# A change to a kernel

A Trainium2 kernel in raw Bass. Each change is traced through the code before it is run; then its result is given, and at the end why.

## The inputs

From the reference program:

~~~python
kernel_name = 'mk_adj_resnorm_d2_adj_128_08a8eb'
_drawn_inputs = setup_inputs
def setup_inputs(seed: int = 0):
    np.random.seed(seed)
    _w = jnp.asarray
    def _rec_inputs():
        import jax
        import jax.numpy as jnp
        _gk = jax.random.key(seed)
        x = -0.000929 + 1 * jax.random.normal(jax.random.fold_in(_gk, 1), (2708, 128), jnp.float32)
        _w = (1.0 + jnp.arange(2708, dtype=jnp.float32)) ** -0.5
        _w = _w / _w.mean()
        _pij = jnp.clip(0.00590842 * _w[:, None] * _w[None, :], 0.0, 1.0)
        _a = jax.random.uniform(jax.random.fold_in(_gk, 2), (2708, 2708)) < _pij
        _af = _a.astype(jnp.float32)
        adj = _af
        return x, adj
    x, adj = _rec_inputs()
    def _L0_gnn_setup():
        import jax, jax.numpy as jnp
        import numpy as np
        N, D = (8192, 128)
        EDGE_PROB = 0.005
        COS_EPS = 1e-08
        key = jax.random.key(seed)
        kx, ka = jax.random.split(key)
        x = jax.random.normal(kx, (N, D), dtype=jnp.float32)
        adj = (jax.random.uniform(ka, (N, N)) < EDGE_PROB).astype(jnp.float32)
        return {'t': jnp.float32(0.0), 'x': x, 'adj': adj, 'alpha': jnp.float32(0.5), 'beta': jnp.float32(1.0)}
    _L0_gnn_all = _L0_gnn_setup()
    _L0_gnn_in = {k: v for k, v in _L0_gnn_all.items() if k in ('t', 'alpha', 'beta', )}
    del _L0_gnn_all
    def _L1_gnn_setup():
        import jax, jax.numpy as jnp
        import numpy as np
        N_NODE = 4096
        N_FEA_IN = 128
        N_FEA_OUT = 128
        key = jax.random.key(seed)
        k_x, k_a, k_w, k_att = jax.random.split(key, 4)
        stdv_w = 1.0 / np.sqrt(N_FEA_OUT)
        stdv_a = 1.0 / np.sqrt(2 * N_FEA_OUT)
        X = jax.random.normal(k_x, (N_NODE, N_FEA_IN), dtype=jnp.float32)
        A = jax.random.uniform(k_a, (N_NODE, N_NODE), dtype=jnp.float32)
        W = jax.random.uniform(k_w, (N_FEA_IN, N_FEA_OUT), minval=-stdv_w, maxval=stdv_w, dtype=jnp.float32)
        a = jax.random.uniform(k_att, (1, 2 * N_FEA_OUT), minval=-stdv_a, maxval=stdv_a, dtype=jnp.float32)
        return {'X': X, 'A': A, 'W': W, 'a': a}
    _L1_gnn_all = _L1_gnn_setup()
    _L1_gnn_in = {k: v for k, v in _L1_gnn_all.items() if k in ('W', 'a', )}
    del _L1_gnn_all
    return {
        "x": x,
        "adj": adj,
        "L0_gnn_t": _L0_gnn_in["t"],
        "L0_gnn_alpha": _L0_gnn_in["alpha"],
        "L0_gnn_beta": _L0_gnn_in["beta"],
        "L1_gnn_W": _L1_gnn_in["W"],
        "L1_gnn_a": _L1_gnn_in["a"],
    }
def setup_inputs(seed=0):
    import zlib
    import numpy as np
    out = dict(_drawn_inputs(seed))
    spreads = {}
    factors = {}
    for name, (base, spread) in spreads.items():
        noise = np.random.default_rng([zlib.crc32(name.encode()), seed]).standard_normal(out[name].shape)
        drawn = base * np.exp(spread * noise) if base else spread * noise
        out[name] = jnp.asarray(drawn.astype(out[name].dtype))
    for name, factor in factors.items():
        out[name] = (out[name] * factor).astype(out[name].dtype)
    return out
~~~

## The kernel

This version passes the check below. Parts that the changes do not touch are left out, as marked.

~~~python
from contextlib import ExitStack
import concourse.bass as bass
from concourse import mybir
P = 128
N = 2708
T = 22
NP = T * P
D = 128
LAST = N - (T - 1) * P
CH = [(c * 452, min(452, N - c * 452)) for c in range(6)]
NC = len(CH)
GRP = [(g * 4, min(4, T - g * 4)) for g in range(6)]
PAIR = [(2 * g, 2) for g in range(T // 2)]
SL = [(0, 6), (6, 6), (12, 6), (18, 4)]
UNITS = [(jt, c) for jt in range(T) for c in range(NC)]
NU = len(UNITS)
XS = 1024.0
SLOPE = 0.01
R1N = 11264
DEG = 456
EARLY = 11
HB = 5
RW = 452
LN_EXP_SET = 6
WN = 2
DS = WN + 1
EMPTY = -2.0 ** 30
MAGIC = 1.5 * 2.0 ** 23
NV5 = 5
TINY = 2.0 ** -64
EMAX = 80.0
NB = 4 * T
LOROWS = 96
BETA_PLAIN = 16.0
LN_EPS = 1e-5
COS_EPS = 1e-8
ALU = mybir.AluOpType
ACT = mybir.ActivationFunctionType
AX = mybir.AxisListType
# ... lines 40 to 45 left out
class Waiting:
    def __init__(self, eng):
        self.eng = eng
        self.met = {}
    def wait_ge(self, sem, value):
        if value > self.met.get(id(sem), 0):
            self.met[id(sem)] = value
            self.eng.wait_ge(sem, value)
    def covered(self):
        return dict(self.met)
    def only(self, met):
        self.met = dict(met)
class Chain:
    def __init__(self, sem):
        self.sem = sem
        self.n = 0
    def step(self, ins):
        self.n += 1
        ins.then_inc(self.sem, 1)
        return self.n
def rows_of(t):
    return P if t < T - 1 else LAST
def adj_resnorm2_kernel(nc, x, adjT, alpha, beta, W, a, rowk, out):
    with ExitStack() as ctx:
        def sb(name, shape, dt=F32):
            return ctx.enter_context(nc.sbuf_tensor(name, shape, dt))
        def sem(name):
            return ctx.enter_context(nc.semaphore(name))
        AT = sb("AT", [P, T, NP], FP8)
        AW = sb("AW", [P, 3, WN, N], FP8)
        FR = sb("FR", [P, 4256])
        EM = sb("EM", [P, T * D // 2])
        R1 = sb("R1", [P, R1N])
        X = sb("X", [P, NP])
        AO = sb("AO", [P, NP])
        XN = sb("XN", [P, NP])
        Wt = sb("Wt", [P, D])
        ident = sb("ident", [P, P])
        ac = sb("ac", [P, 2])[:, :]
        sm = sb("sm", [P, 22])
        st = sb("st", [P, 13, T])
        flag = sb("flag", [1, 1], I32)
        ln = sb("ln", [P, 24])
        ring = sb("ring", [P, 6, RW])
        TL = sb("TL", [P, 2 * RW])
        hb = ring[:, 0:HB, 0:D]
        U = sb("U", [P, P], BF16)
        ones = sb("ones", [P, 1], BF16)
        both = sb("both", [P, P])[:, :]
        iota = sb("iota", [P, P], BF16)
        idx = sb("idx", [P, 4, T], U32)
        kc = sb("kc", [P, 5 + T])
        tab_part, is_u, e_cap, slot0, no_node = (kc[:, q:q + 1] for q in range(5))
        own_tile = kc[:, 5:5 + T]
        win = sb("win", [1, 2 * T + 1], I32)
        RF = ring[:, :, :].rearrange("p s w -> p (s w)")
# ... lines 102 to 108 left out
        PSALL = ctx.enter_context(nc.psum_tensor("PSALL", [P, 8, 512], F32))
# ... lines 110 to 114 left out
        AOT = R1[:, NP:2 * NP]
        ES = R1[:, 2 * NP:3 * NP]
# ... lines 117 to 121 left out
        XWs = X3
# ... lines 123 to 132 left out
        Rw = FR[:, 3378:3378 + WN * T].rearrange("p (q t) -> p q t", q=WN)
        r01w = FR[:, 3422:3422 + WN * T].rearrange("p (q t) -> p q t", q=WN)
# ... lines 135 to 153 left out
        NDEN = T + 2 * DS
        den_f = R1[:, DEN0:DEN0 + T * P]
        den_f3 = den_f.rearrange("p (t j) -> p t j", t=T)
        den_w = R1[:, DEN0:DEN0 + NDEN * P].rearrange("p (t j) -> p t j", t=NDEN)
        den_h = R1[:, DEN0:DEN0 + NDEN * P].bitcast(BF16).rearrange("p (t j c) -> p t j c", t=NDEN, c=2)
        RB1 = DEN0 + NDEN * P
        erb = R1[:, RB1:RB1 + N]
        emptied = EM[:, :].bitcast(BF16)
        sums = [FR[0:NB, q * RW:(q + 1) * RW] for q in range(3)]
        tab = R1[:, RB1 + N:RB1 + N + N // 2].bitcast(BF16)
        rest = RB1 + N + N // 2
        cb3 = cb.rearrange("p (t j) -> p t j", t=T)
        pairs = [RF[:, 0:2 * RW], RF[:, 2 * RW:4 * RW], FR[:, 1408:1408 + 2 * RW], RF[:, 4 * RW:6 * RW]]
        NZ = 4
        tL = [R1[:, rest:rest + 2 * RW], TL[:, :]]
        XWh = X[:, :].bitcast(BF16).rearrange("p (t d c) -> p t d c", t=T, c=2)
        YT = R1[:, 0:NP]
        xpY = R1[:, 2 * NP:3 * NP].bitcast(FP16).rearrange("p (t c d) -> p t c d", t=T, c=2)
        bcol, sig, eal, mone = sm[:, 0:1], sm[:, 1:2], sm[:, 2:3], sm[:, 3:4]
        braw, araw = sm[:, 4:5], sm[:, 5:6]
        half, mhalf = sm[:, 7:8], sm[:, 8:9]
        tiny = sm[:, 9:10]
        onec, colsum = sm[:, 15:16], sm[:, 11:12]
        pm, top = sm[:, 16:17], sm[0:1, 17:18]
        up_x, down_x, up_y, down_y = (sm[:, q:q + 1] for q in range(18, 22))
# ... lines 179 to 211 left out
        s_vals, s_ohl, s_perm = ([sem(f"{n}{k}") for k in "rc"] for n in ("s_vals", "s_ohl", "s_perm"))
        s_both, s_padr, s_lexp, s_thr, s_sU, s_eU, s_wU, s_whi, s_w88, s_blocks = (
            sem(n) for n in ("s_both", "s_padr", "s_lexp", "s_thr", "s_sU", "s_eU", "s_wU", "s_whi", "s_w88", "s_blocks"))
        s_cball, s_cbc, s_mask, s_count, s_win, s_tabs, s_pick, s_ebias, s_tabh, s_tab = (
            sem(n) for n in ("s_cball", "s_cbc", "s_mask", "s_count", "s_win", "s_tabs", "s_pick", "s_ebias",
                             "s_tabh", "s_tab"))
        s_denz, s_dene, s_denb = sem("s_denz"), sem("s_dene"), sem("s_denb")
        s_num, s_ln, s_sub, s_att1, s_alo, s_y, s_xws = (
            sem(n) for n in ("s_num", "s_ln", "s_sub", "s_att1", "s_alo", "s_y", "s_xws"))
# ... lines 221 to 225 left out
        ATd = nc.dram_tensor("ATd", (NP, N // 2), BF16, kind="Internal").ap()
        XWd = nc.dram_tensor("XWd", (NP, D), F32, kind="Internal").ap()
# ... lines 228 to 230 left out
        V, S, G, TE = nc.vector, nc.scalar, nc.gpsimd, nc.tensor
        CONST, ID_OK, PC_OK = 14, 2, 4
        SMALL = [(Wt[:, :], W), (ac, a), (kc[:, :], rowk),
                 (braw, beta.broadcast_to([P, 1])), (araw, alpha.broadcast_to([P, 1]))]
        W_IN = 16 * len(SMALL)
        TAIL = 4
# ... lines 237 to 240 left out
        STEPS = [(kind, t) for t in range(T - 5) for kind in range(2)]
        STEPS += [(kind, t) for kind in (1, 0) for t in range(T - 5, T)]
        STEP = {s: n for n, s in enumerate(STEPS)}
        KEY = [(rcb[:, 0, :], srow), (rcb[:, 1, :], scol)]
        def less_no(n):
            return sum(1 + (t > 0) for _, t in STEPS[:n])
        def wide_of(v):
            (c0, _), (c1, w1) = CH[2 * (v % 3)], CH[2 * (v % 3) + 1]
            return c0, c1 + w1 - c0
        def z_of(v):
            return pairs[v % NZ][:, 0:wide_of(v)[1]]
        def halves_of(v):
            both = z_of(v).bitcast(BF16).rearrange("p (n c) -> p n c", c=2)
            return both[:, :, 1], both[:, :, 0]
        NV = NU // 2
        LAG = 3
        WIN = 5
        FIRST = 4
        out_bank = [(it + 6) % 8 for it in range(T)]
        OBANK, CBANK, EBANK = (6, 4), (2, 3, 4, 5, 0, 1), (4, 5, 7, 4, 5, 7)
        CORDER = (4, 5, 0, 1, 2, 3)
        def moments(it):
            at = 12 + 3 * (it % 4)
            return ln[0:rows_of(it), at:at + 1], ln[0:rows_of(it), at + 1:at + 2], ln[0:rows_of(it), at + 2:at + 3]
# ... lines 265 to 288 left out
        def _(eng):
            gp = Waiting(eng)
            def load_AT(t):
                G.dma_start(AT[:, t, 0:N], adjT[t * P:(t + 1) * P, :]).then_inc(s_AT[t], 16)
# ... lines 293 to 355 left out
            for it in range(T):
# ... lines 357 to 369 left out
                gp.wait_ge(s_rstd, 2 * it + 2)
                G.tensor_scalar(AO3[0:m, it, :], hc[0:m, s, :], mean, rstd, ALU.subtract, ALU.mult).then_inc(s_x1, 1)
            gp.wait_ge(s_xw, len(PAIR))
            gp.wait_ge(s_rc, len(PAIR))
# ... lines 374 to 381 left out
            gp.wait_ge(s_ao, 12)
            def fetch_xw(t):
                G.indirect_dma_start(out=XWs[:, t, :], out_offset=None, in_=XWd,
                                     in_offset=bass.IndirectOffsetOnAxis(ap=idx[:, 1, t:t + 1], axis=0)
                                     ).then_inc(s_AT[t], 16)
            def fetch_rows(jt):
                gp.wait_ge(s_idxw, 1 if jt < FIRST else 2)
                if jt >= 3:
                    gp.wait_ge(s_num, 6 * (jt - 2))
                for q in range(WN):
                    G.indirect_dma_start(out=AW2[:, jt % 3, q, :], out_offset=None, in_=ATd,
                                         in_offset=bass.IndirectOffsetOnAxis(ap=idxw[:, q, jt:jt + 1], axis=0)
                                         ).then_inc(s_AW[jt % 3], 16)
            def split_xw(t):
                gp.wait_ge(s_ohl[0], T)
                gp.wait_ge(s_perm[0], 1)
                gp.wait_ge(s_AT[t], 32)
                if t:
                    gp.wait_ge(s_xws, 3 * t)
                G.tensor_copy(iota[:, :], XWs[:, t, :]).then_inc(s_xws, 1)
                gp.wait_ge(s_xws, 3 * t + 1)
                G.tensor_tensor(XWh[:, t, :, 0], XWs[:, t, :], iota[:, :], ALU.subtract).then_inc(s_xws, 1)
                gp.wait_ge(s_xws, 3 * t + 2)
                G.tensor_copy(XWh[:, t, :, 1], iota[:, :]).then_inc(s_xws, 1)
            gp.wait_ge(s_ATd, 32)
            gp.wait_ge(s_idxc, 1)
            for t in range(6):
                fetch_xw(t)
            for jt in range(2):
                fetch_rows(jt)
            for t in range(2):
                split_xw(t)
            for jt in range(2, T):
                if jt + 4 < T:
                    fetch_xw(jt + 4)
                split_xw(jt)
                fetch_rows(jt)
            gp.wait_ge(s_y, NV)
            gp.wait_ge(s_sub, NV)
            G.memset(YT[:, N:NP], 0.0).then_inc(s_pad, 1)
            for it in range(T):
                m = rows_of(it)
                h = hb[0:m, it % HB, :]
                mean, var, rstd = moments(it)
                gp.wait_ge(s_tail1, TAIL * it + 4)
                G.tensor_scalar(rstd, var, LN_EPS, None, ALU.add).then_inc(s_rstd1, 1)
                gp.wait_ge(s_rstd1, 2 * it + 1)
                G.tensor_tensor(rstd, rstd, mhalf[0:m, :], ALU.pow).then_inc(s_rstd1, 1)
                gp.wait_ge(s_rstd1, 2 * it + 2)
                G.tensor_scalar(h, h, mean, rstd, ALU.subtract, ALU.mult).then_inc(s_fin, 1)
        @block.scalar
        def _(eng):
# ... lines 434 to 445 left out
            av.wait_ge(s_w, W_IN)
            S.activation(eal, araw, ACT.Exp, scale=-1.0).then_inc(s_ealpha, 1)
            def attention(shifted):
                for u, (jt, c) in enumerate(UNITS):
# ... lines 450 to 452 left out
                    if shifted:
                        S.activation(z, z, ACT.Exp).then_inc(s_exp, 1)
                    else:
                        av.wait_ge(s_bcol, 1)
                        S.activation(z, z, ACT.Exp, scale=bcol[0:rows, :]).then_inc(s_exp, 1)
                    av.wait_ge(s_exp, 2 * u + 1)
                    if u >= 6:
# ... lines 460 to 517 left out
            def row_sum(kind, t):
                rows, m = rows_of(t), STEP[kind, t]
                av.wait_ge(s_less, less_no(m + 1))
                av.wait_ge(s_rkset, 1)
                av.wait_ge(s_rowsum, m)
                S.activation(Cb[3][0:rows, 0:(t + 1) * P], Cb[m % 3][0:rows, 0:(t + 1) * P], ACT.Copy,
                             accum_out=racc[kind][0:rows, t:t + 1]).then_inc(s_rowsum, 1)
# ... lines 525 to 539 left out
            av.wait_ge(s_padr, 1)
            S.activation(l_w, srow, ACT.Exp, scale=SLOPE).then_inc(s_lexp, 1)
            av.wait_ge(s_lexp, 1)
            S.activation(lhl[:, 0, :], l_w, ACT.Copy).then_inc(s_lexp, 1)
            row_sum(0, T - 3)
            def spread_out(n):
                t0, nb = GRP[CORDER[n]]
                av.wait_ge(s_cball, n + 1)
                S.activation(cb[:, t0 * P:(t0 + nb) * P], PSALL[:, CBANK[CORDER[n]], 0:nb * P], ACT.Copy).then_inc(s_cbc, 1)
            av.wait_ge(s_sU, 1)
            S.activation(sU, sU, ACT.Exp).then_inc(s_eU, 1)
            spread_out(0)
            spread_out(1)
# ... lines 553 to 559 left out
            def den_exp(jt, wide):
                if not wide:
                    av.wait_ge(s_win, WIN)
                    reg["wide"] = eng.value_load(win[0:1, T + jt:T + jt + 1], min_val=0, max_val=1)
                met = av.covered()
                with eng.If(reg["wide"] == wide):
                    av.wait_ge(s_denz, 3 * (jt + 1))
                    s = T + jt % 2 * DS
                    part = den_w[:, 0:T, :] if wide else den_w[:, s:s + DS, :]
                    S.activation(part, part, ACT.Exp).then_inc(s_dene, 1)
                av.only(met)
            def sums_out(c):
                c0, w = CH[c]
                av.wait_ge(s_blocks, c + 1)
                if c >= 3:
                    av.wait_ge(s_sel, c - 2)
                S.activation(sums[c % 3][:, 0:w], PSALL[0:NB, c, 0:w], ACT.Copy).then_inc(s_sums, 1)
            def table_high(c):
                c0, w = CH[c]
                av.wait_ge(s_sel, c + 1)
                S.activation(tab[:, c0:c0 + w], PSALL[:, c, 0:w], ACT.Copy).then_inc(s_tabh, 1)
# ... lines 581 to 585 left out
            sums_out(3)
            den_exp(0, 0)
            den_exp(0, 1)
            table_high(2)
            def attention_exp(v):
                av.wait_ge(s_c99, 1)
                av.wait_ge(s_sub, v + 1)
                S.activation(z_of(v), z_of(v), ACT.Exp, bias=c99[:, v // 3:v // 3 + 1]).then_inc(s_att1, 1)
            def den_exp_small(jt):
                av.wait_ge(s_denz, 3 * (jt + 1))
                s = T + jt % 2 * DS
                S.activation(den_w[:, s:s + DS, :], den_w[:, s:s + DS, :], ACT.Exp).then_inc(s_dene, 1)
            def layer1(general):
                for v in range(NV):
                    jt, cp = v // 3, v % 3
                    for q in range(2):
                        av.wait_ge(s_num, 2 * v + q + 1)
                        if v >= 2:
                            av.wait_ge(s_sub, v - 1)
                        av.wait_ge(s_const, CONST)
                        S.activation(tL[v % 2][:, q * RW:(q + 1) * RW], PSALL[:, 6 + q, 0:RW], ACT.Ln, bias=tiny).then_inc(s_ln, 1)
                    if v == 0:
                        table_high(3)
                        sums_out(4)
                    if v:
                        attention_exp(v - 1)
                    if general:
                        if cp == 1 and jt + 1 < T:
                            den_exp(jt + 1, 0)
                        if cp == 2 and jt + 1 < T:
                            den_exp(jt + 1, 1)
                    elif cp == 1 and jt + 1 < T:
                        den_exp_small(jt + 1)
                    if v == 1:
                        sums_out(5)
                        table_high(4)
                        table_high(5)
                    if v == 6:
                        S.activation(erb, rb[:, 0:N], ACT.Exp, scale=SLOPE / (1.0 - SLOPE)).then_inc(s_erb, 1)
                attention_exp(NV - 1)
            reg["any"] = eng.value_load(win[0:1, 2 * T:2 * T + 1], min_val=0, max_val=1)
# ... lines 627 to 639 left out
        def _(eng):
            dv = Waiting(eng)
            own = Chain(s_dve)
            def scale_of(n, source, factor, up, down):
                dv.wait_ge(s_scale, 2 * n + 1)
                k = own.step(V.tensor_reduce(top, source[0], AX.X, ALU.max))
                dv.wait_ge(own.sem, k)
                V.tensor_scalar(top, top, 1e-30, None, ALU.max).then_inc(s_top, 1)
                dv.wait_ge(s_scale, 2 * n + 2)
                k = own.step(V.tensor_scalar(down, source[1], factor * 2.0 ** -14, None, ALU.mult))
                dv.wait_ge(own.sem, k)
                V.reciprocal(up, down).then_inc(s_up, 1)
# ... lines 652 to 659 left out
            def split_low(g):
                t0, nb = GRP[g]
                sl = slice(t0 * P, (t0 + nb) * P)
                dv.wait_ge(s_xnh, g + 1)
                V.tensor_tensor(xnl[:, sl], PSALL[:, g % 2, 0:nb * P], xnh[:, sl], ALU.subtract).then_inc(s_xnl, 1)
# ... lines 665 to 772 left out
            def split2(src, dst, up, step):
                V.tensor_scalar(dst[:, :, 0, :], src, up, None, ALU.mult).then_inc(s_xp, 1)
                dv.wait_ge(s_xp, step)
                V.scalar_tensor_tensor(dst[:, :, 1, :], src, up, dst[:, :, 0, :], ALU.mult, ALU.subtract).then_inc(s_xp, 1)
# ... lines 777 to 807 left out
            def norm_in(h, it, sem_, base_):
                m, s = rows_of(it), 6 * (it % 2)
                at = 12 + 3 * (it % 4)
                V.bn_stats(ln[0:m, s:s + 6], h).then_inc(sem_, 1)
                dv.wait_ge(sem_, base_ + 1)
                V.bn_aggr(ln[0:m, at:at + 2], ln[0:m, s:s + 6]).then_inc(sem_, 1)
            def attention_rows(g):
                t0, nb = GRP[g]
                sl = AO3[:, t0:t0 + nb, :]
                dv.wait_ge(s_aoT, g + 1)
                dv.wait_ge(s_dve2, rs_ok)
                V.tensor_tensor(sl, PSALL[:, 6 + g % 2, 0:nb * P].rearrange("p (b d) -> p b d", b=nb),
                                rrs[:, t0:t0 + nb].unsqueeze(2).broadcast_to([P, nb, D]), ALU.mult).then_inc(s_ao, 1)
                dv.wait_ge(s_ao, 2 * g + 1)
                dv.wait_ge(s_xs, 4)
                V.tensor_tensor(sl, sl, X3[:, t0:t0 + nb, :], ALU.subtract).then_inc(s_ao, 1)
# ... lines 824 to 860 left out
            def hots(kind):
                dv.wait_ge(s_iota, 2)
                for t in range(T):
                    V.tensor_scalar(ohl[:, t, :], iota[:, :], wk[:, 3, t:t + 1], None,
                                    ALU.is_equal).then_inc(s_ohl[kind], 1)
            def places(kind):
                V.tensor_scalar(rhs[:, :, 0, :], ohh, pcol, None, ALU.mult).then_inc(s_vals[kind], 1)
                V.tensor_tensor(rhs[:, :, 1, :], ohh, base.unsqueeze(2).broadcast_to([P, T, T]),
                                ALU.mult).then_inc(s_vals[kind], 1)
            def thirds(kind):
                val, f = KEY[kind][1], wk[:, 4, :]
                k = own.step(V.tensor_copy(parts[:, 0, :], val))
                dv.wait_ge(s_dve2, k)
                k = own.step(V.tensor_tensor(f, val, parts[:, 0, :], ALU.subtract))
                dv.wait_ge(s_dve2, k)
                k = own.step(V.tensor_copy(parts[:, 1, :], f))
                dv.wait_ge(s_dve2, k)
                return own.step(V.tensor_tensor(parts[:, 2, :], f, parts[:, 1, :], ALU.subtract))
            def valued(kind, k):
                dv.wait_ge(s_dve2, k)
                for q in range(3):
                    V.tensor_tensor(rhs[:, :, 2 + q, :], ohh, parts[:, q, :].unsqueeze(2).broadcast_to([P, T, T]),
                                    ALU.mult).then_inc(s_vals[kind], 1)
            def in_order(kind, dst):
                ps = PSALL[:, OBANK[kind], 0:NV5 * T].rearrange("p (q t) -> p q t", q=NV5)
                dv.wait_ge(s_perm[kind], 1)
                k = own.step(V.tensor_copy(wk[:, 1, :], ps[:, 2, :]))
                dv.wait_ge(s_dve2, k)
                k = own.step(V.tensor_tensor(wk[:, 1, :], wk[:, 1, :], ps[:, 3, :], ALU.add))
                dv.wait_ge(s_dve2, k)
                return V.tensor_tensor(dst, wk[:, 1, :], ps[:, 4, :], ALU.add)
            def place(kind):
                ps = PSALL[:, OBANK[kind], 0:NV5 * T].rearrange("p (q t) -> p q t", q=NV5)
                dv.wait_ge(s_perm[kind], 1)
                k = own.step(V.tensor_copy(wk[:, 5, :], ps[:, 0, :]))
                dv.wait_ge(s_dve2, k)
                return wk[:, 5, :], ps[:, 1, :]
# ... lines 898 to 944 left out
            def per_node(row):
                return row.unsqueeze(2).broadcast_to([P, T, T])
            def per_tile(row):
                return row.unsqueeze(1).broadcast_to([P, T, T])
# ... lines 949 to 970 left out
            k = own.step(V.tensor_scalar(first_col, first_col, MAGIC, None, ALU.add))
            dv.wait_ge(s_win, 1)
            V.tensor_tensor(nf, nf, n_above, ALU.subtract).then_inc(s_win, 1)
            dv.wait_ge(s_dve2, k)
            first_ok = own.step(V.tensor_scalar(first_col, first_col, -MAGIC, float(P), ALU.add, ALU.mult))
            dv.wait_ge(s_win, 2)
            k = own.step(V.tensor_scalar(kind_, nf, P + 0.5, None, ALU.is_gt))
            V.tensor_scalar(widef, nf, WN * P + 0.5, None, ALU.is_gt).then_inc(s_win, 1)
            dv.wait_ge(s_win, 3)
            dv.wait_ge(s_dve2, k)
            V.tensor_tensor(kind_, kind_, widef, ALU.add).then_inc(s_win, 1)
            k = own.step(V.tensor_reduce(any_wide, widef, AX.X, ALU.max))
            dv.wait_ge(s_win, 4)
            dv.wait_ge(s_dve2, k)
            V.tensor_copy(win[0:1, :], FR[0:1, 3840 + T:3841 + 3 * T]).then_inc(s_win, 1)
            V.memset(tabs[:, 0, 1, T - 1:T], 0.0).then_inc(s_tabs, 1)
            V.memset(tabs[:, 1, 1, T - 1:T], EMPTY).then_inc(s_tabs, 1)
            def without_empty(c):
                c0, w = CH[c]
                dv.wait_ge(s_emptymm, c + 1)
                V.scalar_tensor_tensor(rb[:, c0:c0 + w], rb[:, c0:c0 + w], 1.0 - SLOPE, PSALL[:, EBANK[c], 0:w],
                                       ALU.mult, ALU.add).then_inc(s_rbm, 1)
# ... lines 993 to 1008 left out
            def window_rows(j0, j1, done):
                J = j1 - j0
                parts_ = prod[:, 0:4 * J * T].rearrange("p (k j b) -> p k j b", k=4, j=J)
                k = own.step(V.tensor_tensor(parts_, oh[:, j0:j1, :].unsqueeze(1).broadcast_to([P, 4, J, T]),
                                             tabs[:, :, :, :].rearrange("p v q t -> p (v q) t").unsqueeze(2).broadcast_to([P, 4, J, T]),
                                             ALU.mult))
                dv.wait_ge(s_dve2, k)
                k = own.step(V.tensor_reduce(picked[:, :, j0:j1], parts_, AX.X, ALU.add))
                dv.wait_ge(s_dve2, k)
                V.tensor_scalar(idxw[:, :, j0:j1], picked[:, 0:2, j0:j1], float(N), None, ALU.add).then_inc(s_idxw, 1)
                k = own.step(V.tensor_tensor(outside[:, :, j0:j1], picked[:, 2:4, j0:j1],
                                             above_all[:, j0:j1].unsqueeze(1).broadcast_to([P, WN, J]), ALU.is_gt))
                dv.wait_ge(s_dve2, k)
                V.scalar_tensor_tensor(Rw[:, :, j0:j1], outside[:, :, j0:j1], EMPTY, picked[:, 2:4, j0:j1],
                                       ALU.mult, ALU.add).then_inc(s_pick, 1)
                dv.wait_ge(s_pick, done - 1)
                V.tensor_scalar(r01w[:, :, j0:j1], Rw[:, :, j0:j1], SLOPE, None, ALU.mult).then_inc(s_pick, 1)
            where = {}
            def small_scores(jt):
                s = T + jt % 2 * DS
                if jt >= 2:
                    dv.wait_ge(s_num, 6 * (jt - 1))
                dv.wait_ge(s_pick, 2 if jt < FIRST else 4)
                V.tensor_scalar(den_w[:, s, :], cb3[:, jt, :], e_bias[:, jt:jt + 1], e_cap, ALU.add, ALU.min).then_inc(s_denz, 1)
                for q in range(WN):
                    V.tensor_scalar(den_w[:, s + 1 + q, :], cb3[:, jt, :], Rw[:, q, jt:jt + 1], r01w[:, q, jt:jt + 1],
                                    ALU.add, ALU.max).then_inc(s_denz, 1)
            def small_halves(jt):
                s = T + jt % 2 * DS
                dv.wait_ge(s_dene, jt + 1)
                V.tensor_tensor(den_h[:, s + 1:s + DS, :, 0], den_w[:, s + 1:s + DS, :], den_h[:, s + 1:s + DS, :, 1],
                                ALU.subtract).then_inc(s_denb, 1)
                V.tensor_tensor(den_h[LOROWS:P, s, :, 1], den_w[LOROWS:P, s, :], den_h[LOROWS:P, s, :, 1],
                                ALU.subtract).then_inc(s_denb, 1)
            def den_scores(jt):
                dv.wait_ge(s_win, WIN)
                dv.wait_ge(s_pick, 2 if jt < FIRST else 4)
                dv.wait_ge(s_ebias, 1)
                dv.wait_ge(s_cbc, 6)
                where["wide"] = eng.value_load(win[0:1, T + jt:T + jt + 1], min_val=0, max_val=1)
                met = dv.covered()
                with eng.If(where["wide"] == 0):
                    small_scores(jt)
                dv.only(met)
            def den_halves(jt):
                met = dv.covered()
                with eng.If(where["wide"] == 0):
                    small_halves(jt)
                dv.only(met)
            def den_all(jt):
                met = dv.covered()
                with eng.If(where["wide"] == 1):
                    if jt:
                        dv.wait_ge(s_num, 6 * jt)
                    dv.wait_ge(s_cbc, 6)
                    dv.wait_ge(s_padr, 2)
                    V.tensor_tensor(den_f3, cb3[:, jt, :].unsqueeze(1).broadcast_to([P, T, P]),
                                    srow.unsqueeze(2).broadcast_to([P, T, P]), ALU.add).then_inc(s_denz, 1)
                    dv.wait_ge(s_denz, 3 * jt + 1)
                    V.tensor_tensor(den_f3, den_f3, r01n.unsqueeze(2).broadcast_to([P, T, P]), ALU.max).then_inc(s_denz, 2)
                    dv.wait_ge(s_dene, jt + 1)
                    V.tensor_tensor(den_h[:, 0:T, :, 0], den_f3, den_h[:, 0:T, :, 1], ALU.subtract).then_inc(s_denb, 2)
                dv.only(met)
            def table(c):
                c0, w = CH[c]
                dv.wait_ge(s_tabh, c + 1)
                V.scalar_tensor_tensor(tab[:, c0:c0 + w], tab[:, c0:c0 + w], tab_part, PSALL[:, c, 0:w],
                                       ALU.mult, ALU.add).then_inc(s_tab, 1)
# ... lines 1077 to 1084 left out
            def attention_scores(v):
                c0, w = wide_of(v)
                dv.wait_ge(s_negc, 1)
                dv.wait_ge(s_rbm, 6)
                dv.wait_ge(s_ln, 2 * v + 2)
                if v >= NZ:
                    dv.wait_ge(s_y, v - NZ + 1)
                V.scalar_tensor_tensor(z_of(v), rb[:, c0:c0 + w], negc[:, v // 3:v // 3 + 1], tL[v % 2][:, 0:w],
                                       ALU.max, ALU.subtract).then_inc(s_sub, 1)
            def attention_low(v):
                high, lower = halves_of(v)
                dv.wait_ge(s_att1, v + 1)
                V.tensor_tensor(lower, z_of(v), high, ALU.subtract).then_inc(s_alo, 1)
            def layer1(general):
                for v in range(NV):
                    jt, cp = v // 3, v % 3
                    attention_scores(v)
                    if v:
                        attention_low(v - 1)
                    if jt + 1 < T:
                        if general:
                            if cp == 0:
                                den_scores(jt + 1)
                            if cp == 1:
                                den_halves(jt + 1)
                            if cp == 2:
                                den_all(jt + 1)
                        else:
                            if cp == 0:
                                small_scores(jt + 1)
                            if cp == 1:
                                small_halves(jt + 1)
                    if v == 0:
                        table(3)
                        window_rows(FIRST, T, 4)
                    if v == 1:
                        table(4)
                        table(5)
                attention_low(NV - 1)
            table(2)
            where["any"] = eng.value_load(win[0:1, 2 * T:2 * T + 1], min_val=0, max_val=1)
# ... lines 1126 to 1135 left out
            for p in range(3):
                c0, w = wide_of(p)
                w1 = CH[2 * p + 1][1]
                dv.wait_ge(s_y, NV - 3 + p + 1)
                if w == 2 * RW:
                    V.tensor_tensor(YT[:, c0:c0 + w].rearrange("p (q w) -> p q w", q=2), PSALL[:, 2 * p:2 * p + 2, 0:RW],
# ... lines 1142 to 1151 left out
            dv.wait_ge(s_dve2, k)
            V.scalar_tensor_tensor(pm, up_y, -1.0, down_y, ALU.mult, ALU.max).then_inc(s_pm, 1)
            scale_of(1, (PSALL[0:1, 6, 0:P], PSALL[:, 6, 0:1]), 1.0, up_y, down_y)
            dv.wait_ge(s_up, 2)
            for g, (t0, nb) in enumerate(GRP):
                dv.wait_ge(s_yhi, g + 1)
                V.scalar_tensor_tensor(xpY[:, t0:t0 + nb, 1, :], PSALL[:, g, 0:nb * P].rearrange("p (b d) -> p b d", b=nb), up_y,
                                       xpY[:, t0:t0 + nb, 0, :], ALU.mult, ALU.subtract).then_inc(s_ylo, 1)
            for it in range(T):
                m = rows_of(it)
# ... lines 1162 to 1174 left out
        def _(eng):
            pe = Waiting(eng)
            def scale_of(n, bank):
                pe.wait_ge(s_pm, n + 1)
                pe.wait_ge(s_const, ID_OK)
                TE.transpose(PSALL[0:1, bank, 0:P], pm, ident[:, :]).then_inc(s_scale, 1)
                pe.wait_ge(s_top, n + 1)
                pe.wait_ge(s_const, CONST)
                TE.matmul(PSALL[:, bank, 0:1], orow, top, start=True, stop=True).then_inc(s_scale, 1)
# ... lines 1184 to 1196 left out
            def logits(jt, c, b):
                rows, (c0, w) = rows_of(jt), CH[c]
                pe.wait_ge(s_xnl, 6)
                for k, (lh, rh) in enumerate(((xnh, xnh), (xnh, xnl), (xnl, xnh))):
                    m = TE.matmul(PSALL[0:rows, b, 0:w], lh[:, jt * P:jt * P + rows], rh[:, c0:c0 + w],
                                  start=(k == 0), stop=(k == 2))
                return m
# ... lines 1204 to 1260 left out
            def spread(it):
                for k, (t0, nt) in enumerate(SL):
                    pe.wait_ge(s_xp, 3 * (k + 1))
                    for jt in range(t0, t0 + nt):
                        ins = TE.matmul(PSALL[:, it % 4, 0:2 * D], AT[:, jt, it * P:(it + 1) * P], xp[:, jt, :, :].rearrange("p c d -> p (c d)"),
                                        start=(jt == 0), stop=(jt == T - 1))
                ins.then_inc(s_spread, 1)
# ... lines 1268 to 1299 left out
            def col_sums(kind, t):
                rows, m = rows_of(t), STEP[kind, t]
                pe.wait_ge(s_less, less_no(m + 1))
                if t == 0:
                    pe.wait_ge(s_rs, 2)
                    pe.wait_ge(s_ao, 9)
                    TE.matmul(PSALL[:, 6 - kind, 0:T], U[0:1, :], U[0:1, 0:T], start=True, stop=False)
                for b in range(t + 1):
                    ins = TE.matmul(PSALL[:, 6 - kind, b:b + 1], Cb[m % 3][0:rows, b * P:(b + 1) * P],
                                    ones[0:rows, :], start=False, stop=(t == T - 1 and b == t))
                ins.then_inc(s_rkmm, 1)
# ... lines 1311 to 1354 left out
            def ordered(kind):
                pe.wait_ge(s_vals[kind], 5)
                for t in range(T):
                    pe.wait_ge(s_ohl[kind], t + 1)
                    ins = TE.matmul(PSALL[:, OBANK[kind], 0:NV5 * T], ohl[:, t, :],
                                    rhs[:, t, :, :].rearrange("p q b -> p (q b)"),
                                    start=(t == 0), stop=(t == T - 1))
                ins.then_inc(s_perm[kind], 1)
            def block_sums(c):
                c0, w = CH[c]
                pe.wait_ge(s_w88, 3)
                pe.wait_ge(s_idxc, 1)
                pe.wait_ge(s_cbc, c + 1)
                if c >= 4:
                    pe.wait_ge(s_rbm, c)
                for t in range(T):
                    m = TE.matmul(PSALL[0:NB, c, 0:w], w88[:, t, :], AT[:, t, c0:c0 + w], start=(t == 0), stop=(t == T - 1))
                m.then_inc(s_blocks, 1)
            def spread_c(g):
                t0, nb = GRP[g]
                pe.wait_ge(s_c99, 1)
                pe.wait_ge(s_idxc, 1)
                for q in range(nb):
                    m = TE.matmul(PSALL[:, CBANK[g], q * P:(q + 1) * P], c99[:, t0 + q:t0 + q + 1].broadcast_to([P, P]),
                                  ident[:, :], start=True, stop=True)
                m.then_inc(s_cball, 1)
            def empties(c):
                c0, w = CH[c]
                pe.wait_ge(s_wE, 3 + T)
                pe.wait_ge(s_gset, 5)
                pe.wait_ge(s_cbc, 6)
                pe.wait_ge(s_win, 2)
                if c >= 3:
                    pe.wait_ge(s_rbm, c - 2)
                TE.matmul(PSALL[:, EBANK[c], 0:w], onesb, emptied[:, c0:c0 + w], start=True, stop=True).then_inc(s_emptymm, 1)
            def both_parts(c):
                c0, w = CH[c]
                pe.wait_ge(s_sums, c + 1)
                pe.wait_ge(s_both, 4)
                TE.matmul(PSALL[:, c, 0:w], both[0:NB, :], sums[c % 3][:, 0:w], start=True, stop=True).then_inc(s_sel, 1)
# ... lines 1395 to 1399 left out
            pe.wait_ge(s_ncs, 1)
            TE.matmul(PSALL[:, 7, 0:T - 1], lasts[:, 0, :], ncs[:, 0:T - 1], start=True, stop=True).then_inc(s_ends, 1)
            TE.matmul(PSALL[:, 7, T - 1:T], lasts[:, 1, :], ncs[:, T - 1:T], start=True, stop=True).then_inc(s_ends, 1)
            TE.matmul(PSALL[:, 7, T:2 * T], selr, ncs, start=True, stop=True).then_inc(s_ends, 1)
            for g in CORDER:
                spread_c(g)
# ... lines 1406 to 1424 left out
            reg, kinds = {}, {}
            def small_sums(v, tiles):
                jt, s = v // 3, T + v // 3 % 2 * DS
                for h in range(2):
                    b, (c0, w) = 6 + h, CH[2 * (v % 3) + h]
                    if v and 0 in tiles:
                        pe.wait_ge(s_ln, 2 * v - 1 + h)
                    for q in tiles:
                        for part in (1, 0):
                            TE.matmul(PSALL[:, b, 0:w], den_h[:, s + 1 + q, :, part], AW[:, jt % 3, q, c0:c0 + w],
                                      start=(q == 0 and part == 1), stop=False)
            def table_sums(v):
                s = T + v // 3 % 2 * DS
                for h in range(2):
                    b, (c0, w) = 6 + h, CH[2 * (v % 3) + h]
                    TE.matmul(PSALL[:, b, 0:w], den_h[:, s, :, 1], tab[:, c0:c0 + w], start=False, stop=True).then_inc(s_num, 1)
            def wide_sums(v):
                for h in range(2):
                    b, (c0, w) = 6 + h, CH[2 * (v % 3) + h]
                    if v:
                        pe.wait_ge(s_ln, 2 * v - 1 + h)
                    for t in range(T):
                        for part in (1, 0):
                            m = TE.matmul(PSALL[:, b, 0:w], den_h[:, t, :, part], AT[:, t, c0:c0 + w],
                                          start=(t == 0 and part == 1), stop=(t == T - 1 and part == 0))
                    m.then_inc(s_num, 1)
            def num(v, general):
                jt = v // 3
                if v % 3 == 0:
                    kinds[jt] = eng.value_load(win[0:1, jt:jt + 1], min_val=0, max_val=2)
                pe.wait_ge(s_denb, 2 * (jt + 1))
                pe.wait_ge(s_AW[jt % 3], 16 * WN * (jt // 3 + 1))
                pe.wait_ge(s_rbm, NC)
                pe.wait_ge(s_tab, min(2 * v + 2, NC))
                if general:
                    met = pe.covered()
                    with eng.If(kinds[jt] == 2):
                        wide_sums(v)
                    pe.only(met)
                    with eng.If(kinds[jt] == 1):
                        small_sums(v, (0, 1))
                        table_sums(v)
                    pe.only(met)
                    with eng.If(kinds[jt] == 0):
                        small_sums(v, (0,))
                        table_sums(v)
                    pe.only(met)
                else:
                    small_sums(v, (0,))
                    met = pe.covered()
                    with eng.If(kinds[jt] == 1):
                        small_sums(v, (1,))
                    pe.only(met)
                    table_sums(v)
            def xw_product(p):
                jt, high, lower = p // 3, *halves_of(p)
                pe.wait_ge(s_alo, p + 1)
                pe.wait_ge(s_xws, 3 * (jt + 1))
                for q in range(2):
                    c = 2 * (p % 3) + q
                    part_of = slice(q * RW, q * RW + CH[c][1])
                    for k, (part, att) in enumerate(((1, high), (1, lower), (0, high))):
                        m = TE.matmul(PSALL[:, c, 0:CH[c][1]], XWh[:, jt, :, part], att[:, part_of],
                                      start=(jt == 0 and k == 0), stop=(jt == T - 1 and k == 2))
                m.then_inc(s_y, 1)
            def layer1(general):
                for v in range(NV + LAG):
                    if v == 2:
                        both_parts(5)
                    if v < NV:
                        num(v, general)
                    if v == 0:
                        both_parts(3)
                        block_sums(4)
                    if v == 1:
                        block_sums(5)
                        both_parts(4)
                    if v >= LAG:
                        xw_product(v - LAG)
            pe.wait_ge(s_win, WIN)
            reg["any"] = eng.value_load(win[0:1, 2 * T:2 * T + 1], min_val=0, max_val=1)
            met = pe.covered()
# ... lines 1507 to 1512 left out
            for g, (t0, nb) in enumerate(GRP):
                pe.wait_ge(s_YTd, min(NC, ((t0 + nb) * P - 1) // CH[0][1] + 1))
                if g == 5:
                    pe.wait_ge(s_pad, 2)
# ... lines 1517 to 1520 left out
            def output(it, jt):
                return TE.matmul(PSALL[:, out_bank[it], 0:2 * D], AT[:, jt, it * P:(it + 1) * P], xpY[:, jt, :, :].rearrange("p c d -> p (c d)"),
                                 start=(jt == 0), stop=(jt == T - 1))
# ... lines 1524 to 1536 left out
def kernel(x, adj, L0_gnn_t, L0_gnn_alpha, L0_gnn_beta, L1_gnn_W, L1_gnn_a):
# ... lines 1538 to 1544 left out
    at = np.zeros((NP, N), adj.dtype)
# ... lines 1546 to 1561 left out
    args = [nc.dram_tensor(f"in_{k}", v.shape, mybir.dt.from_np(v.dtype), kind="ExternalInput").ap()
            for k, v in arrays.items()]
    args.append(nc.dram_tensor("out_0", (N, D), F32, kind="ExternalOutput").ap())
# ... lines 1565 to 1568 left out
~~~

## The check

Each version is built for the chip and then run in the instruction-level simulator with its race detector on. The run must end, and the outputs must be finite and agree with the reference within bounds. A version can fail by a data race, a semaphore race, a deadlock, NaN or inf, wrong values, a read of memory that it has not written, or a refusal by the build. The simulator fills memory that was never written with NaN and refuses most reads of bytes that still belong to an earlier tile.

## Change 1, to the kernel above

~~~diff
--- before.py
+++ after.py
@@ -88,6 +88,7 @@
         ln = sb("ln", [P, 24])
         ring = sb("ring", [P, 6, RW])
         TL = sb("TL", [P, 2 * RW])
+        XW2 = sb("XW2", [P, 4, 2, D], BF16)
         hb = ring[:, 0:HB, 0:D]
         U = sb("U", [P, P], BF16)
         ones = sb("ones", [P, 1], BF16)
@@ -166,7 +167,6 @@
         pairs = [RF[:, 0:2 * RW], RF[:, 2 * RW:4 * RW], FR[:, 1408:1408 + 2 * RW], RF[:, 4 * RW:6 * RW]]
         NZ = 4
         tL = [R1[:, rest:rest + 2 * RW], TL[:, :]]
-        XWh = X[:, :].bitcast(BF16).rearrange("p (t d c) -> p t d c", t=T, c=2)
         YT = R1[:, 0:NP]
         xpY = R1[:, 2 * NP:3 * NP].bitcast(FP16).rearrange("p (t c d) -> p t c d", t=T, c=2)
         bcol, sig, eal, mone = sm[:, 0:1], sm[:, 1:2], sm[:, 2:3], sm[:, 3:4]
@@ -393,16 +393,12 @@
                                          in_offset=bass.IndirectOffsetOnAxis(ap=idxw[:, q, jt:jt + 1], axis=0)
                                          ).then_inc(s_AW[jt % 3], 16)
             def split_xw(t):
-                gp.wait_ge(s_ohl[0], T)
-                gp.wait_ge(s_perm[0], 1)
                 gp.wait_ge(s_AT[t], 32)
-                if t:
-                    gp.wait_ge(s_xws, 3 * t)
-                G.tensor_copy(iota[:, :], XWs[:, t, :]).then_inc(s_xws, 1)
-                gp.wait_ge(s_xws, 3 * t + 1)
-                G.tensor_tensor(XWh[:, t, :, 0], XWs[:, t, :], iota[:, :], ALU.subtract).then_inc(s_xws, 1)
-                gp.wait_ge(s_xws, 3 * t + 2)
-                G.tensor_copy(XWh[:, t, :, 1], iota[:, :]).then_inc(s_xws, 1)
+                if t >= 4:
+                    gp.wait_ge(s_y, 3 * (t - 3))
+                G.tensor_copy(XW2[:, t % 4, 1, :], XWs[:, t, :]).then_inc(s_xws, 1)
+                gp.wait_ge(s_xws, 2 * t + 1)
+                G.tensor_tensor(XW2[:, t % 4, 0, :], XWs[:, t, :], XW2[:, t % 4, 1, :], ALU.subtract).then_inc(s_xws, 1)
             gp.wait_ge(s_ATd, 32)
             gp.wait_ge(s_idxc, 1)
             for t in range(6):
@@ -411,11 +407,37 @@
                 fetch_rows(jt)
             for t in range(2):
                 split_xw(t)
-            for jt in range(2, T):
-                if jt + 4 < T:
-                    fetch_xw(jt + 4)
-                split_xw(jt)
-                fetch_rows(jt)
+            def halves(jt):
+                s = T + jt % 2 * DS
+                kind = eng.value_load(win[0:1, jt:jt + 1], min_val=0, max_val=2)
+                gp.wait_ge(s_dene, jt + 1)
+                met = gp.covered()
+                with eng.If(kind == 1):
+                    G.tensor_tensor(den_h[:, s + 1:s + DS, :, 0], den_w[:, s + 1:s + DS, :], den_h[:, s + 1:s + DS, :, 1],
+                                    ALU.subtract).then_inc(s_denb, 1)
+                gp.only(met)
+                with eng.Else():
+                    G.tensor_tensor(den_h[:, s + 1, :, 0], den_w[:, s + 1, :], den_h[:, s + 1, :, 1], ALU.subtract).then_inc(s_denb, 1)
+                gp.only(met)
+            def layer1(general):
+                for jt in range(2, T):
+                    fetch_rows(jt)
+                    if not general:
+                        halves(jt - 1)
+                    if jt + 4 < T:
+                        fetch_xw(jt + 4)
+                    split_xw(jt)
+                if not general:
+                    halves(T - 1)
+            gp.wait_ge(s_win, WIN)
+            any_is_wide = eng.value_load(win[0:1, 2 * T:2 * T + 1], min_val=0, max_val=1)
+            met = gp.covered()
+            with eng.If(any_is_wide == 0):
+                layer1(False)
+            gp.only(met)
+            with eng.Else():
+                layer1(True)
+            gp.only(met)
             gp.wait_ge(s_y, NV)
             gp.wait_ge(s_sub, NV)
             G.memset(YT[:, N:NP], 0.0).then_inc(s_pad, 1)
@@ -592,9 +614,14 @@
                 av.wait_ge(s_sub, v + 1)
                 S.activation(z_of(v), z_of(v), ACT.Exp, bias=c99[:, v // 3:v // 3 + 1]).then_inc(s_att1, 1)
             def den_exp_small(jt):
+                kind = eng.value_load(win[0:1, jt:jt + 1], min_val=0, max_val=2)
                 av.wait_ge(s_denz, 3 * (jt + 1))
                 s = T + jt % 2 * DS
-                S.activation(den_w[:, s:s + DS, :], den_w[:, s:s + DS, :], ACT.Exp).then_inc(s_dene, 1)
+                met = av.covered()
+                with eng.If(kind == 1):
+                    S.activation(den_w[:, s + 2, :], den_w[:, s + 2, :], ACT.Exp)
+                av.only(met)
+                S.activation(den_w[:, s:s + 2, :], den_w[:, s:s + 2, :], ACT.Exp).then_inc(s_dene, 1)
             def layer1(general):
                 for v in range(NV):
                     jt, cp = v // 3, v % 3
@@ -1024,20 +1051,36 @@
                 dv.wait_ge(s_pick, done - 1)
                 V.tensor_scalar(r01w[:, :, j0:j1], Rw[:, :, j0:j1], SLOPE, None, ALU.mult).then_inc(s_pick, 1)
             where = {}
-            def small_scores(jt):
+            kinds = {}
+            def score(jt, q):
+                s = T + jt % 2 * DS
+                return V.tensor_scalar(den_w[:, s + 1 + q, :], cb3[:, jt, :], Rw[:, q, jt:jt + 1], r01w[:, q, jt:jt + 1],
+                                       ALU.add, ALU.max)
+            def small_scores(jt, usual):
                 s = T + jt % 2 * DS
                 if jt >= 2:
                     dv.wait_ge(s_num, 6 * (jt - 1))
                 dv.wait_ge(s_pick, 2 if jt < FIRST else 4)
+                if usual:
+                    kinds[jt] = eng.value_load(win[0:1, jt:jt + 1], min_val=0, max_val=2)
+                    met = dv.covered()
+                    with eng.If(kinds[jt] == 1):
+                        score(jt, 1)
+                    dv.only(met)
+                    score(jt, 0).then_inc(s_denz, 2)
+                else:
+                    for q in range(WN):
+                        score(jt, q).then_inc(s_denz, 1)
                 V.tensor_scalar(den_w[:, s, :], cb3[:, jt, :], e_bias[:, jt:jt + 1], e_cap, ALU.add, ALU.min).then_inc(s_denz, 1)
-                for q in range(WN):
-                    V.tensor_scalar(den_w[:, s + 1 + q, :], cb3[:, jt, :], Rw[:, q, jt:jt + 1], r01w[:, q, jt:jt + 1],
-                                    ALU.add, ALU.max).then_inc(s_denz, 1)
             def small_halves(jt):
                 s = T + jt % 2 * DS
                 dv.wait_ge(s_dene, jt + 1)
                 V.tensor_tensor(den_h[:, s + 1:s + DS, :, 0], den_w[:, s + 1:s + DS, :], den_h[:, s + 1:s + DS, :, 1],
                                 ALU.subtract).then_inc(s_denb, 1)
+                sums_half(jt)
+            def sums_half(jt):
+                s = T + jt % 2 * DS
+                dv.wait_ge(s_dene, jt + 1)
                 V.tensor_tensor(den_h[LOROWS:P, s, :, 1], den_w[LOROWS:P, s, :], den_h[LOROWS:P, s, :, 1],
                                 ALU.subtract).then_inc(s_denb, 1)
             def den_scores(jt):
@@ -1048,7 +1091,7 @@
                 where["wide"] = eng.value_load(win[0:1, T + jt:T + jt + 1], min_val=0, max_val=1)
                 met = dv.covered()
                 with eng.If(where["wide"] == 0):
-                    small_scores(jt)
+                    small_scores(jt, False)
                 dv.only(met)
             def den_halves(jt):
                 met = dv.covered()
@@ -1111,9 +1154,9 @@
                                 den_all(jt + 1)
                         else:
                             if cp == 0:
-                                small_scores(jt + 1)
+                                small_scores(jt + 1, True)
                             if cp == 1:
-                                small_halves(jt + 1)
+                                sums_half(jt + 1)
                     if v == 0:
                         table(3)
                         window_rows(FIRST, T, 4)
@@ -1448,6 +1491,13 @@
                             m = TE.matmul(PSALL[:, b, 0:w], den_h[:, t, :, part], AT[:, t, c0:c0 + w],
                                           start=(t == 0 and part == 1), stop=(t == T - 1 and part == 0))
                     m.then_inc(s_num, 1)
+            def tile_sums(v):
+                small_sums(v, (0,))
+                met = pe.covered()
+                with eng.If(kinds[v // 3] == 1):
+                    small_sums(v, (1,))
+                pe.only(met)
+                table_sums(v)
             def num(v, general):
                 jt = v // 3
                 if v % 3 == 0:
@@ -1461,30 +1511,20 @@
                     with eng.If(kinds[jt] == 2):
                         wide_sums(v)
                     pe.only(met)
-                    with eng.If(kinds[jt] == 1):
-                        small_sums(v, (0, 1))
-                        table_sums(v)
-                    pe.only(met)
-                    with eng.If(kinds[jt] == 0):
-                        small_sums(v, (0,))
-                        table_sums(v)
+                    with eng.Else():
+                        tile_sums(v)
                     pe.only(met)
                 else:
-                    small_sums(v, (0,))
-                    met = pe.covered()
-                    with eng.If(kinds[jt] == 1):
-                        small_sums(v, (1,))
-                    pe.only(met)
-                    table_sums(v)
+                    tile_sums(v)
             def xw_product(p):
                 jt, high, lower = p // 3, *halves_of(p)
                 pe.wait_ge(s_alo, p + 1)
-                pe.wait_ge(s_xws, 3 * (jt + 1))
+                pe.wait_ge(s_xws, 2 * (jt + 1))
                 for q in range(2):
                     c = 2 * (p % 3) + q
                     part_of = slice(q * RW, q * RW + CH[c][1])
                     for k, (part, att) in enumerate(((1, high), (1, lower), (0, high))):
-                        m = TE.matmul(PSALL[:, c, 0:CH[c][1]], XWh[:, jt, :, part], att[:, part_of],
+                        m = TE.matmul(PSALL[:, c, 0:CH[c][1]], XW2[:, jt % 4, part, :], att[:, part_of],
                                       start=(jt == 0 and k == 0), stop=(jt == T - 1 and k == 2))
                 m.then_inc(s_y, 1)
             def layer1(general):
~~~

### Trace

1. The hunks in order.
- New SBUF tensor `XW2` [P, 4, 2, D] BF16; the alias `XWh` on `X` goes.
- `split_xw` writes `XW2[:, t % 4]`, drops the waits on `s_ohl[0]`, `s_perm[0]` and `s_xws` 3t, adds a wait on `s_y`, and increments `s_xws` twice per tile instead of three times.
- Pool gains `halves`, which reads `win`, waits `s_dene`, writes `den_h` and increments `s_denb`. The Pool loop moves into If/Else on the any-wide flag.
- ScalarE `den_exp_small` does slot s+2 only for kind 1.
- VectorE `small_scores(jt, usual)` makes the second score conditional and moves the `s_denz` increments; `sums_half` is split out of `small_halves`.
- PE gets `tile_sums`, an Else in the general path, `s_xws` 2(jt+1), and `XW2` as stationary operand.

2. Space. `XW2` takes 4·2·128·2 = 2048 bytes per partition. Printed tensors: AT 61952, AW 16248, FR 17024, EM 5632, R1 45056, X, AO and XN 33792, ring 10848, TL 3616, the rest about 4 KB. That is about 198.2 KB, and 200.2 KB after the change, against about 212,800 bytes usable. Lines 102 to 108 are not visible, but about 12 KB is spare over the printed ones.

3. Is a slot of `XW2` rewritten while PE still reads it? `split_xw(4)` writes slot 0 after `gp.wait_ge(s_y, 3 * (t - 3))` = 3. `xw_product` increments `s_y` once per p, and p = 0, 1, 2 are tile 0. At t = 12 the value is 27, so tile 8 is done; at t = 21 it is 54, so tile 17 is done, the last user of slot 1. Each count matches the previous owner exactly.

4. The read of the high half. Copy t brings the total issued to 2t+1, and `gp.wait_ge(s_xws, 2 * t + 1)` precedes the subtract. Every earlier increment is needed for that count, so the eight cores are all past the copy. PE waits 2(jt+1). Could copy jt+1 supply the second count before subtract jt ends? Each Pool core takes instructions in order and an instruction completes only when all eight cores finish, so copy jt+1 cannot complete ahead of subtract jt.

5. Operand layout. Part 1 is the bf16 copy and part 0 the remainder. `xw_product` uses (1, high), (1, lower), (0, high), the same products as the old c index, with a contiguous [P, 128] operand. Values agree.

6. The removed waits. `s_ohl[0]` and `s_perm[0]` guarded `iota`, which Pool no longer writes here. They also preceded `fetch_xw(6)` onwards, which writes `X` tiles. Those fetches now follow `fetch_rows(2)`, which needs `s_idxw` ≥ 1, and the wait on `s_win` = 5. The window computation uses the ordered row data, and `in_order` waits `s_perm[kind]`. The exact call order is in omitted lines. Tiles 0 to 5 of `X` were already fetched before the removed waits, and nothing printed places `ohl` or `rhs` in `X`. No printed line turns this into a hazard.

7. `s_denb` now has two incrementing engines. Tile 0 is still done by the conditional VectorE helpers, 2 counts. For tile 1, Pool `halves(1)` gives 1 and VectorE `sums_half(1)` gives 1; PE waits 4. Can `sums_half(2)` count in place of `halves(1)`? It is issued at v = 4, after `attention_scores(3)`, which waits `s_ln` 8; that needs both `s_num` increments of v = 3, and `num(3)` had waited `s_denb` 4. So `halves(1)` is complete. Can `halves(2)` count in place of `sums_half(1)`? It waits `s_dene` 3, from `den_exp_small(2)` at v = 4 on ScalarE, after the Ln of v = 4, again behind `num(3)`. The same holds for any jt up to 21. The count is unambiguous.

8. Coverage of `halves`. Iterations jt = 2..21 call it for 1..20, then `halves(T - 1)` does 21. With tile 0 done elsewhere, all 22 tiles get 2 counts. In the general mode Pool does none, and `small_halves` gives 1 plus `sums_half` 1, or `den_all` gives 2.

9. Deadlock through Pool's queue? PE tile 10 needs `halves(10)`, in iteration 11. Before it come `split_xw(10)`, waiting `s_y` 21, and `fetch_rows(11)`, waiting `s_num` 54. `s_y` 21 is p = 20, issued at v = 23, tile 7; `s_num` 54 is tile 8 done. Both precede tile 10. `xw_product(30)` at v = 33 needs `split_xw(10)`, already issued. For jt = 4, `fetch_rows` needs `s_idxw` 2, given at v = 0 on VectorE. At the end, `halves(21)` follows `split_xw(21)`, waiting `s_y` 54: p = 53 at v = 56, tile 18, before v = 63. No cycle.

10. `s_denz`. In the usual path `score(jt, 0).then_inc(s_denz, 2)` plus the column line's 1 gives 3. `score(jt, 1)` carries no increment but precedes both. Is its completion covered? VectorE is strict FIFO, and `hots` with PE's wait `t + 1` already depends on one engine's increments arriving in issue order. The later increment therefore covers the earlier write. On ScalarE the unsignalled exp of s+2 likewise precedes the signalled exp of s:s+2; the regions are disjoint, so neither needs the other's result.

11. Unwritten or stale slots. For kind 0 in the usual mode, from tile 1 on, slot s+2 is not scored, exponentiated, split or multiplied: Pool's Else takes only s+1, and PE's `small_sums(v, (1,))` sits under kind 1. All four engines load the same `win[0:1, jt:jt + 1]`. Pool waits `s_win` 5 first, ScalarE waits it in `den_exp(0, 0)`, VectorE in `den_scores`, and PE before its flag load. Kind 2 cannot occur in the usual mode.

12. Overwrites of den slots. `small_scores(jt)` waits `s_num` 6(jt−1), so PE finished tile jt−2, which had waited for both splits. Pool's split writes slots s+1 and s+2; `sums_half` writes slot s, rows 96 to 127. Disjoint. The Pool subtract touches only SBUF, with fp32 and bf16 inputs as the removed split had, and each output half lies in the word of its own element.

13. PE general path. The Else covers kinds 0 and 1. `small_sums(v, (0,))` waits `s_ln` for both banks 6 and 7 and starts each group; (1,) adds, and `table_sums` stops. The groups lie in different banks, so the changed order across h is harmless. `only(met)` emits nothing between If and Else. The outer branch lines of the other engines are omitted, so nested If/Else handling in the builder is not shown.

14. Weighing. No fault was found. The riskiest new access is PE's read of `den_h` behind the two-engine `s_denb`, closed from tile 1 on by `dv.wait_ge(s_ln, 2 * v + 2)` before `sums_half` and `gp.wait_ge(s_dene, jt + 1)` before `halves`. Residual risk lies in the unsignalled writes of step 10, the omitted aliases and the nested branches. The forecast is that the version passes.

Verdict before the run: it passes the check (chance of passing: 81 in 100).

### Result

The version passed the check. It also gave the right result on a Trainium2 chip.

## Why change 1 passed

A near version failed with a data race:

~~~text
RaceCondition: Serialization hazard (Pool instruction with Q7 core 6 reading SBUF partitions 96-111 then Pool instruction with Q7 core 0 reading SBUF partitions 96-111): the earlier instruction completes at semaphore $129 >= 32 and engine Pool has only waited for $129 >= 0 when the current instruction issues; two Q7 cores both reading, or both writing, the same 16 SBUF partitions at the same time can corrupt data and hang the Pool engine (seen on trn2 hardware). Make the Pool engine wait for the earlier instruction's completion before it issues the current one.
Earlier instruction:
[cut]
~~~

From that version to this one:

~~~diff
--- before.py
+++ after.py
@@ -420,7 +420,4 @@
                     G.tensor_tensor(den_h[:, s + 1, :, 0], den_w[:, s + 1, :], den_h[:, s + 1, :, 1], ALU.subtract).then_inc(s_denb, 1)
                 gp.only(met)
-                gp.wait_ge(s_denb, 2 * jt + 1)
-                G.tensor_tensor(den_h[LOROWS:P, s, :, 1], den_w[LOROWS:P, s, :], den_h[LOROWS:P, s, :, 1],
-                                ALU.subtract).then_inc(s_denb, 1)
             def layer1(general):
                 for jt in range(2, T):
@@ -1081,4 +1078,8 @@
                 V.tensor_tensor(den_h[:, s + 1:s + DS, :, 0], den_w[:, s + 1:s + DS, :], den_h[:, s + 1:s + DS, :, 1],
                                 ALU.subtract).then_inc(s_denb, 1)
+                sums_half(jt)
+            def sums_half(jt):
+                s = T + jt % 2 * DS
+                dv.wait_ge(s_dene, jt + 1)
                 V.tensor_tensor(den_h[LOROWS:P, s, :, 1], den_w[LOROWS:P, s, :], den_h[LOROWS:P, s, :, 1],
                                 ALU.subtract).then_inc(s_denb, 1)
@@ -1155,4 +1156,6 @@
                             if cp == 0:
                                 small_scores(jt + 1, True)
+                            if cp == 1:
+                                sums_half(jt + 1)
                     if v == 0:
                         table(3)
~~~

The place most likely to break is the work moved to Pool. The change gives Pool the halves of slots s+1 and s+2, and these operands start at partition 0, as do the `XW2` instructions. In them core 6 always serves partitions 96-111. The split of `den_h[LOROWS:P, s, :, 1]` stays on VectorE in `sums_half`.

The near version issued that split as `G.tensor_tensor`. Its operands start at partition 96, so Q7 core 0 takes 96-111. The message names that access against an earlier Pool instruction in which core 6 reads 96-111. The earlier one completes at 32 on a semaphore for which Pool had waited only for 0. Likely it is an indirect DMA: both `fetch_rows` on `s_AW[jt % 3]` and `fetch_xw` on `s_AT[t]` reach 32. The line `gp.wait_ge(s_denb, 2 * jt + 1)` orders the split behind other halves, not behind a gather.

The rule comes from the message: two Q7 cores must not both read, or both write, the same 16 partitions unless Pool has waited for the earlier instruction's completion. In the original kernel the same subtract was protected by standing on VectorE.

Pool and VectorE now share `s_denb`. `attention_scores` waits `s_ln` at `2 * v + 2` before each `sums_half` in `layer1`, so `num` has already consumed the previous tile's counts.

The trace in hindsight. The forecast was right. Step 7 decided it: `sums_half(2)` at v = 4 follows `s_ln` 8, which needs `num(3)` and its `s_denb` 4, and `halves(2)` waits `s_dene` 3, again behind `num(3)`, so the two incrementing engines cannot replace each other's counts. Steps 3 and 9 recount correctly. However, steps 4 and 12 considered instruction order and disjoint bytes, never which Q7 core serves which partitions, so the hazard of the near version was not tested. Step 6 rested partly on left-out call order, step 11 on an unprinted `den_scores` call and step 13 on unprinted branch lines. The pass settles for this build and these inputs the doubts about unsignalled writes, hidden aliases and nested branches.

To carry over. When work moves to Pool, check the start partition of each operand: a slice starting at 96 puts core 0 on partitions that core 6 serves in full-height instructions, so every earlier full-height Pool instruction that reads those partitions where the new one reads them, or writes them where it writes them, indirect DMAs included, needs a completion wait or an explicit drain.
